# GAT kernel prologue reworked: query scores computed as an extra projection column, one fused exponential, and the query row rebuilt by a PE transpose and a DRAM broadcast

A Trainium2 kernel in raw Bass, reviewed for correctness before it was run.

## The reference

~~~python
import numpy as np
import jax
import jax.numpy as jnp
def _softmax(x, axis=-1):
    return jax.nn.softmax(x, axis=axis)
def _gelu(x):
    return jax.nn.gelu(x, approximate=True)
def _silu(x):
    return jax.nn.silu(x)
def _sigmoid(x):
    return jax.nn.sigmoid(x)
def _layernorm(x, axis=-1, eps=1e-5):
    m = jnp.mean(x, axis=axis, keepdims=True)
    v = jnp.var(x, axis=axis, keepdims=True)
    return (x - m) / jnp.sqrt(v + eps)
def _scatter_add(tgt, idx, src, axis=0):
    return tgt.at[idx].add(src)
def _segment_sum(src, seg, n):
    return jax.ops.segment_sum(src, seg, n)
kernel_name = 'mk_adj_resnorm_d1_adj_128_955b45'
def setup_inputs(seed: int = 0):
    np.random.seed(seed)
    _w = jnp.asarray
    def _rec_inputs():
        import jax
        import jax.numpy as jnp
        _gk = jax.random.key(seed)
        x = -0.000929 + 1 * jax.random.normal(jax.random.fold_in(_gk, 1), (8192, 128), jnp.float32)
        _w = (1.0 + jnp.arange(8192, dtype=jnp.float32)) ** -0.5
        _w = _w / _w.mean()
        _pij = jnp.clip(0.000976562 * _w[:, None] * _w[None, :], 0.0, 1.0)
        _a = jax.random.uniform(jax.random.fold_in(_gk, 2), (8192, 8192)) < _pij
        adj = _a.astype(jnp.int32)
        return x, adj
    x, adj = _rec_inputs()
    def _L0_gnn_setup():
        import jax, jax.numpy as jnp
        import numpy as np
        NEG_INF = -1000000000.0
        key = jax.random.key(seed)
        k1, k2, k3, k4 = jax.random.split(key, 4)
        N, Fin, Fout = (8192, 128, 128)
        h = jax.random.normal(k1, (N, Fin), dtype=jnp.float32)
        adj = jax.random.randint(k2, (N, N), 0, 2, dtype=jnp.int32)
        W = jax.random.normal(k3, (Fin, Fout), dtype=jnp.float32) * (1.0 / np.sqrt(Fin))
        a = jax.random.normal(k4, (2 * Fout,), dtype=jnp.float32) * (1.0 / np.sqrt(2 * Fout))
        return {'h': h, 'adj': adj, 'W': W, 'a': a}
    _L0_gnn_all = _L0_gnn_setup()
    _L0_gnn_in = {k: v for k, v in _L0_gnn_all.items() if k in ('W', 'a', )}
    del _L0_gnn_all
    return {
        "x": x,
        "adj": adj,
        "L0_gnn_W": _L0_gnn_in["W"],
        "L0_gnn_a": _L0_gnn_in["a"],
    }
def reference(x, adj, L0_gnn_W, L0_gnn_a):
    import jax
    import jax.numpy as jnp
    def _L0_gnn_ref(h, adj, W, a):
        import jax, jax.numpy as jnp
        import numpy as np
        NEG_INF = -1000000000.0
        Fout = W.shape[1]
        Wh = h @ W
        a1, a2 = (a[:Fout], a[Fout:])
        s_key = Wh @ a1
        s_qry = Wh @ a2
        e = jax.nn.leaky_relu(s_qry[:, None] + s_key[None, :], negative_slope=0.2)
        scores = jnp.where(adj > 0, e, jnp.float32(NEG_INF))
        attention = jax.nn.softmax(scores, axis=1)
        h_prime = attention @ Wh
        return jax.nn.elu(h_prime)
    x = _layernorm(x + _L0_gnn_ref(x, adj, L0_gnn_W, L0_gnn_a), axis=-1)
    return x
_drawn_inputs = setup_inputs
def setup_inputs(seed=0):
    import zlib
    import numpy as np
    out = dict(_drawn_inputs(seed))
    spreads = {}
    factors = {}
    for name, (base, spread) in spreads.items():
        noise = np.random.default_rng([zlib.crc32(name.encode()), seed]).standard_normal(out[name].shape)
        drawn = base * np.exp(spread * noise) if base else spread * noise
        out[name] = jnp.asarray(drawn.astype(out[name].dtype))
    for name, factor in factors.items():
        out[name] = (out[name] * factor).astype(out[name].dtype)
    return out
~~~

## The kernel before

This version passed the check below.

~~~python
from contextlib import ExitStack
import concourse.bass as bass
from concourse import mybir
def build(nc, xT, x, adjT, W, WT, a, out):
    F32, BF16, I32 = mybir.dt.float32, mybir.dt.bfloat16, mybir.dt.int32
    ALU, ACT, AX = mybir.AluOpType, mybir.ActivationFunctionType, mybir.AxisListType
    P = 128
    N, D = x.shape
    GQ = 1024
    NG = N // GQ
    T = GQ // P
    NB = N // P
    BPC = 2
    SLOTS = 4
    BPS = BPC * SLOTS
    SPG = NB // BPS
    STEPS = NG * SPG
    E = D + 1
    QC = 512
    CPQ = 4
    QUARTERS = N // (QC * CPQ)
    KPP = QC // P
    SLOPE = 0.8
    OPEN = 2.0 ** 96
    LIMIT = 2.0 ** 95
    EPS = 1e-5
    ctx = ExitStack()
    with ctx:
        def sb(name, shape, dt=F32):
            return ctx.enter_context(nc.sbuf_tensor(name, shape, dt))
        def sem(name):
            return ctx.enter_context(nc.semaphore(name))
        w_ext = sb("w_ext", [P, E])
        w_t = sb("w_t", [P, D])
        a_t = sb("a_t", [P, 2])
        wa2 = sb("wa2", [P, P])
        r_all = sb("r_all", [P, N])
        v_all = sb("v_all", [P, NB, E])
        kcol = sb("kcol", [P, NB])
        bcol = sb("bcol", [P, NB])
        ucol = sb("ucol", [P, NB])
        kmax_p = sb("kmax_p", [P, 1])
        kmax = sb("kmax", [P, 1])
        rbias = sb("rbias", [P, 1])
        xsum_q = sb("xsum_q", [P, QUARTERS])
        xsum = sb("xsum", [P, 1])
        xmean = sb("xmean", [P, P])
        wh_mean = sb("wh_mean", [P, D])
        eps = sb("eps", [P, 1])
        adj = sb("adj", [P, SLOTS, BPC * GQ], I32)
        mask = sb("mask", [P, SLOTS, BPC * GQ], BF16)
        wts = sb("wts", [P, BPS, GQ])
        x_t = wts[:, :, :].rearrange("p b q -> p (b q)")
        x_res = sb("x_res", [P, 2, GQ])
        h = sb("h", [P, GQ])
        neg = sb("neg", [P, GQ])
        y = sb("y", [P, GQ])
        o = sb("o", [P, 2, GQ])
        den = sb("den", [P, T])
        lone = sb("lone", [P, T])
        rden = sb("rden", [P, T])
        stats = sb("stats", [P, T, 6])
        msum = sb("msum", [P, T])
        mdif = sb("mdif", [P, T])
        qsum = sb("qsum", [P, T])
        mean = sb("mean", [P, T])
        var = sb("var", [P, T])
        std = sb("std", [P, T])
        rstd = sb("rstd", [P, T])
        acc = [ctx.enter_context(nc.psum_tensor(f"acc{i}", [P, T, 256], F32)) for i in range(2)]
        s_w = sem("weights_loaded")
        s_xt = [sem(f"xT_loaded{i}") for i in range(QUARTERS)]
        s_adj = [sem(f"adj_loaded{i}") for i in range(SLOTS)]
        s_wa = sem("wa_in_psum")
        s_wext = sem("w_ext_ready")
        s_whp = sem("wh_piece_in_psum")
        s_qp = sem("q_piece_in_psum")
        s_whc = sem("wh_piece_copied")
        s_qc = sem("q_piece_copied")
        s_kp = sem("kmax_of_partitions")
        s_km = sem("kmax_ready")
        s_kc = sem("kprime_ready")
        s_bu = sem("b_and_u_ready")
        s_re = sem("r_exponential_ready")
        s_v = sem("v_scaled")
        s_xm = sem("xmean_ready")
        s_mp = sem("wh_mean_in_psum")
        s_pre = sem("vector_prologue_steps")
        s_mask = sem("masks_ready")
        s_wts = sem("weight_tiles_ready")
        s_used = sem("weight_tiles_used")
        s_epi = sem("vector_epilogue_steps")
        s_neg = sem("neg_ready")
        s_exp = sem("exp_ready")
        s_var = sem("variance_ready")
        s_std = sem("std_ready")
        s_xr = [sem(f"x_res_loaded{i}") for i in range(2)]
        s_o = sem("out_tile_ready")
        s_st = [sem(f"out_stored{i}") for i in range(2)]
        block = ctx.enter_context(nc.Block())
        @block.sync
        def _(sp):
            sp.dma_start(w_t[:, :], WT).then_inc(s_w, 16)
            sp.dma_start(a_t[:, :], a).then_inc(s_w, 16)
            sp.dma_start(w_ext[:, 0:D], W).then_inc(s_w, 16)
            for i in range(QUARTERS):
                n = N // QUARTERS
                sp.dma_start(x_t[:, i * n:(i + 1) * n], xT[:, i * n:(i + 1) * n]).then_inc(s_xt[i], 16)
            for c in range(SLOTS):
                sp.dma_start(adj[:, c, :], adjT[c, :, :]).then_inc(s_adj[c], 16)
            with sp.Fori(1, STEPS) as s:
                for c in range(SLOTS):
                    sp.wait_ge(s_mask, SLOTS * s + (c - SLOTS + 1))
                    sp.dma_start(adj[:, c, :], adjT[bass.ds(SLOTS * s + c, 1), :, :].rearrange("o p n -> (o p) n"))\
                        .then_inc(s_adj[c], 16)
        @block.gpsimd
        def _(pool):
            pool.wait_ge(s_kp, 1)
            nc.gpsimd.partition_all_reduce(kmax[:, :], kmax_p[:, :], P, bass.bass_isa.ReduceOp.max).then_inc(s_km, 1)
            pool.wait_ge(s_bu, 1)
            for s in range(SPG):
                v = v_all[:, s * BPS:(s + 1) * BPS, :]
                nc.gpsimd.tensor_tensor(v, v, bcol[:, s * BPS:(s + 1) * BPS].unsqueeze(2).to_broadcast([P, BPS, E]),
                                        ALU.mult).then_inc(s_v, 1)
            xg = x.rearrange("(g t p) d -> g p t d", t=T, p=P)
            og = out.rearrange("(g t p) d -> g p t d", t=T, p=P)
            def load(par, g):
                pool.dma_start(x_res[:, par, :].rearrange("p (t d) -> p t d", d=D),
                               xg[bass.ds(g, 1), :, :, :].rearrange("o p t d -> (o p) t d")).then_inc(s_xr[par], 16)
            def store(par, g):
                pool.wait_ge(s_o, g + 1)
                pool.dma_start(og[bass.ds(g, 1), :, :, :].rearrange("o p t d -> (o p) t d"),
                               o[:, par, :].rearrange("p (t d) -> p t d", d=D)).then_inc(s_st[par], 16)
            load(0, 0)
            load(1, 1)
            with pool.Fori(0, NG // 2 - 1) as gp:
                for par in range(2):
                    store(par, 2 * gp + par)
                    pool.wait_ge(s_var, 2 * gp + (par + 1))
                    load(par, 2 * gp + (par + 2))
            for par in range(2):
                store(par, NG - 2 + par)
            for par in range(2):
                pool.wait_ge(s_st[par], 16 * (NG // 2))
        @block.scalar
        def _(act):
            for n in range(QUARTERS * CPQ):
                act.wait_ge(s_qp, n + 1)
                nc.scalar.copy(r_all[:, n * QC:(n + 1) * QC], acc[1][:, 2 * (n % 4):2 * (n % 4) + 2, :]
                               .rearrange("p t c -> p (t c)")).then_inc(s_qc, 1)
            act.wait_ge(s_kc, 1)
            nc.scalar.activation(bcol[:, :], kcol[:, :], ACT.Exp)
            nc.scalar.activation(ucol[:, :], kcol[:, :], ACT.Exp, scale=-SLOPE).then_inc(s_bu, 1)
            act.wait_ge(s_qc, QUARTERS * CPQ)
            for i in range(SLOTS):
                r = r_all[:, i * (N // SLOTS):(i + 1) * (N // SLOTS)]
                nc.scalar.activation(r, r, ACT.Exp, bias=rbias[:, :], scale=SLOPE).then_inc(s_re, 1)
            def masks(s, first=False):
                for c in range(SLOTS):
                    act.wait_ge(s_adj[c], 16 * s + 16)
                    if not first:
                        act.wait_ge(s_wts, BPS * s + (BPC * (c + 1) - BPS))
                    nc.scalar.activation(mask[:, c, :], adj[:, c, :], ACT.Relu, scale=OPEN).then_inc(s_mask, 1)
            def exp_part(g):
                act.wait_ge(s_neg, g + 1)
                nc.scalar.activation(neg[:, :], neg[:, :], ACT.Exp).then_inc(s_exp, 1)
            def std_part(g):
                act.wait_ge(s_var, g + 1)
                nc.scalar.activation(std[:, :], var[:, :], ACT.Sqrt, bias=eps[:, :]).then_inc(s_std, 1)
            masks(0, first=True)
            with act.Fori(1, SPG) as s:
                masks(s)
            with act.Fori(1, NG) as g:
                for k in range(3):
                    masks(SPG * g + k)
                exp_part(g - 1)
                masks(SPG * g + 3)
                std_part(g - 1)
                with act.Fori(4, SPG) as k:
                    masks(SPG * g + k)
            exp_part(NG - 1)
            std_part(NG - 1)
        @block.vector
        def _(dve):
            steps = [0]
            def after(ins):
                steps[0] += 1
                ins.then_inc(s_pre, 1)
                dve.wait_ge(s_pre, steps[0])
            nc.vector.memset(eps[:, :], EPS)
            dve.wait_ge(s_w, 48)
            dve.wait_ge(s_wa, 1)
            nc.vector.tensor_copy(w_ext[:, D:E], acc[0][:, 0, 0:1])
            nc.vector.tensor_copy(wa2[:, :], acc[0][:, 0, 1:2].to_broadcast([P, P])).then_inc(s_wext, 1)
            for n in range(QUARTERS * CPQ):
                dve.wait_ge(s_whp, n + 1)
                nc.vector.tensor_copy(v_all[:, n * KPP:(n + 1) * KPP, :],
                                      acc[0][:, KPP * (n % 2):KPP * (n % 2) + KPP, 0:E]).then_inc(s_whc, 1)
                if n % CPQ == CPQ - 1:
                    i = n // CPQ
                    dve.wait_ge(s_xt[i], 16)
                    after(nc.vector.reduce_sum(xsum_q[:, i:i + 1], x_t[:, i * QC * CPQ:(i + 1) * QC * CPQ], AX.X))
            dve.wait_ge(s_whc, QUARTERS * CPQ)
            nc.vector.reduce_max(kmax_p[:, :], v_all[:, :, D], AX.X).then_inc(s_kp, 1)
            after(nc.vector.reduce_sum(xsum[:, :], xsum_q[:, :], AX.X))
            nc.vector.tensor_scalar(xmean[:, :], xsum[:, 0:1].to_broadcast([P, P]), 1.0 / N, None, ALU.mult)\
                .then_inc(s_xm, 1)
            dve.wait_ge(s_km, 1)
            nc.vector.tensor_scalar(rbias[:, :], kmax[:, :], SLOPE, None, ALU.mult)
            after(nc.vector.tensor_scalar(kcol[:, :], v_all[:, :, D], kmax[:, 0:1], None, ALU.subtract))
            nc.vector.memset(v_all[:, :, D:E], 1.0).then_inc(s_kc, 1)
            dve.wait_ge(s_bu, 1)
            nc.vector.tensor_scalar(ucol[:, :], ucol[:, :], LIMIT, None, ALU.min)
            for i in range(SLOTS):
                r = r_all[:, i * (N // SLOTS):(i + 1) * (N // SLOTS)]
                dve.wait_ge(s_re, i + 1)
                nc.vector.tensor_scalar(r, r, LIMIT, None, ALU.min)
            dve.wait_ge(s_mp, 1)
            after(nc.vector.tensor_copy(wh_mean[:, :], acc[1][:, 0, 0:D]))
            def weights(g, k, first=False):
                s = SPG * g + k
                for b in range(BPS):
                    if b % BPC == 0:
                        dve.wait_ge(s_mask, SLOTS * s + (b // BPC + 1))
                    if not first:
                        dve.wait_ge(s_used, BPS * s + (b - BPS + 1))
                    nc.vector.scalar_tensor_tensor(
                        out=wts[:, b, :], in0=r_all[:, bass.ds(g * GQ, GQ)], scalar=ucol[:, bass.ds(k * BPS + b, 1)],
                        in1=mask[:, b // BPC, (b % BPC) * GQ:(b % BPC + 1) * GQ], op0=ALU.max, op1=ALU.min,
                    ).then_inc(s_wts, 1)
            EPI = 11
            def chain(g, n, ins):
                ins.then_inc(s_epi, 1)
                dve.wait_ge(s_epi, EPI * g + n)
            def tiles(ap):
                return ap.rearrange("p (t d) -> p t d", d=D)
            def wide(ap):
                return ap.unsqueeze(2).to_broadcast([P, T, D])
            def attend(g, par):
                A = acc[par]
                dve.wait_ge(s_used, NB * g + NB)
                chain(g, 1, nc.vector.tensor_scalar(lone[:, :], A[:, :, D], 0.0, None, ALU.is_equal))
                chain(g, 2, nc.vector.tensor_tensor(den[:, :], A[:, :, D], lone[:, :], ALU.add))
                chain(g, 3, nc.vector.reciprocal(rden[:, :], den[:, :]))
                nc.vector.tensor_tensor(tiles(y[:, :]), wh_mean[:, :].unsqueeze(1).to_broadcast([P, T, D]),
                                        wide(lone[:, :]), ALU.mult)
                ins = nc.vector.tensor_tensor(tiles(h[:, :]), A[:, :, 0:D], wide(rden[:, :]), ALU.mult)
                chain(g, 4, ins)
                chain(g, 5, nc.vector.tensor_tensor(h[:, :], h[:, :], y[:, :], ALU.add))
                nc.vector.tensor_scalar(neg[:, :], h[:, :], 0.0, None, ALU.min).then_inc(s_neg, 1)
            def residual(g, par, turn):
                dve.wait_ge(s_exp, g + 1)
                chain(g, 6, nc.vector.scalar_tensor_tensor(out=y[:, :], in0=h[:, :], scalar=0.0, in1=neg[:, :],
                                                           op0=ALU.max, op1=ALU.add))
                dve.wait_ge(s_xr[par], 16 * turn + 16)
                ins = nc.vector.scalar_tensor_tensor(out=y[:, :], in0=y[:, :], scalar=-1.0, in1=x_res[:, par, :],
                                                     op0=ALU.add, op1=ALU.add)
                chain(g, 7, ins)
                for t in range(T):
                    last = nc.vector.bn_stats(stats[:, t, :], y[:, t * D:(t + 1) * D])
                chain(g, 8, last)
                m_e, m_o, q_e, q_o = (stats[:, :, i] for i in (1, 4, 2, 5))
                nc.vector.tensor_tensor(msum[:, :], m_e, m_o, ALU.add)
                nc.vector.tensor_tensor(mdif[:, :], m_e, m_o, ALU.subtract)
                chain(g, 9, nc.vector.tensor_tensor(qsum[:, :], q_e, q_o, ALU.add))
                nc.vector.tensor_scalar(mean[:, :], msum[:, :], 0.5, None, ALU.mult)
                chain(g, 10, nc.vector.scalar_tensor_tensor(out=mdif[:, :], in0=mdif[:, :], scalar=0.25,
                                                            in1=mdif[:, :], op0=ALU.mult, op1=ALU.mult))
                nc.vector.scalar_tensor_tensor(out=var[:, :], in0=qsum[:, :], scalar=1.0 / D, in1=mdif[:, :],
                                               op0=ALU.mult, op1=ALU.add).then_inc(s_var, 1)
            def normalise(g, par, turn, first=False):
                dve.wait_ge(s_std, g + 1)
                chain(g, 11, nc.vector.reciprocal(rstd[:, :], std[:, :]))
                if not first:
                    dve.wait_ge(s_st[par], 16 * turn)
                for t in range(T):
                    last = nc.vector.tensor_scalar(o[:, par, t * D:(t + 1) * D], y[:, t * D:(t + 1) * D],
                                                   mean[:, t:t + 1], rstd[:, t:t + 1], ALU.subtract, ALU.mult)
                last.then_inc(s_o, 1)
            def group(g, par, turn, first=False):
                weights(g, 0)
                weights(g, 1)
                attend(g - 1, par)
                weights(g, 2)
                residual(g - 1, par, turn)
                weights(g, 3)
                normalise(g - 1, par, turn, first)
                with dve.Fori(4, SPG) as k:
                    weights(g, k)
            weights(0, 0, first=True)
            with dve.Fori(1, SPG) as k:
                weights(0, k)
            group(1, 0, 0, first=True)
            group(2, 1, 0, first=True)
            with dve.Fori(1, NG // 2 - 1) as gp:
                group(2 * gp + 1, 0, gp)
                group(2 * gp + 2, 1, gp)
            group(NG - 1, 0, NG // 2 - 1)
            attend(NG - 1, 1)
            residual(NG - 1, 1, NG // 2 - 1)
            normalise(NG - 1, 1, NG // 2 - 1)
        @block.tensor
        def _(pe):
            pe.wait_ge(s_w, 48)
            nc.tensor.matmul(acc[0][:, 0, 0:2], w_t[:, :], a_t[:, :], start=True, stop=True).then_inc(s_wa, 1)
            pe.wait_ge(s_wext, 1)
            for n in range(QUARTERS * CPQ):
                if n % CPQ == 0:
                    pe.wait_ge(s_xt[n // CPQ], 16)
                if n >= 2:
                    pe.wait_ge(s_whc, n - 1)
                for b in range(KPP):
                    c = (n * KPP + b) * P
                    last = nc.tensor.matmul(acc[0][:, KPP * (n % 2) + b, 0:E], x_t[:, c:c + P], w_ext[:, :],
                                            start=True, stop=True)
                last.then_inc(s_whp, 1)
                if n >= 4:
                    pe.wait_ge(s_qc, n - 3)
                nc.tensor.matmul(acc[1][:, 2 * (n % 4):2 * (n % 4) + 2, :].rearrange("p t c -> p (t c)"), wa2[:, :],
                                 x_t[:, n * QC:(n + 1) * QC], start=True, stop=True).then_inc(s_qp, 1)
            pe.wait_ge(s_xm, 1)
            pe.wait_ge(s_qc, QUARTERS * CPQ)
            nc.tensor.matmul(acc[1][:, 0, 0:D], xmean[:, :], w_ext[:, 0:D], start=True, stop=True).then_inc(s_mp, 1)
            def products(g, par, k, begin=False, end=False):
                s = SPG * g + k
                for b in range(BPS):
                    pe.wait_ge(s_wts, BPS * s + (b + 1))
                    for t in range(T):
                        last = nc.tensor.matmul(acc[par][:, t, 0:E], wts[:, b, t * P:(t + 1) * P],
                                                v_all[:, bass.ds(BPS * k + b, 1), :].rearrange("p o e -> p (o e)"),
                                                start=begin and b == 0 and t % 2 == 0,
                                                stop=end and b == BPS - 1, skip_group_check=True)
                    last.then_inc(s_used, 1)
            def group(g, par):
                products(g, par, 0, begin=True)
                with pe.Fori(1, SPG - 1) as k:
                    products(g, par, k)
                products(g, par, SPG - 1, end=True)
            pe.wait_ge(s_v, 1)
            products(0, 0, 0, begin=True)
            with pe.Fori(1, SPG - 1) as k:
                pe.wait_ge(s_v, k + 1)
                products(0, 0, k)
            pe.wait_ge(s_v, SPG)
            products(0, 0, SPG - 1, end=True)
            group(1, 1)
            with pe.Fori(1, NG // 2) as gp:
                for par in range(2):
                    pe.wait_ge(s_neg, 2 * gp + (par - 1))
                    group(2 * gp + par, par)
def kernel(x, adj, L0_gnn_W, L0_gnn_a):
    import numpy as np
    import concourse.bacc as bacc
    from concourse.bass_utils import run_bass_kernel_spmd
    x, adj, W, a = (np.asarray(v) for v in (x, adj, L0_gnn_W, L0_gnn_a))
    n, d = x.shape
    P, GQ, BPC = 128, 1024, 2
    adjT = adj.T.reshape(n // P // BPC, BPC, P, n // GQ, GQ).transpose(3, 0, 2, 1, 4)
    arrays = {
        "xT": np.ascontiguousarray(x.T),
        "x": np.ascontiguousarray(x),
        "adjT": np.ascontiguousarray(adjT).reshape(-1, P, BPC * GQ),
        "W": np.ascontiguousarray(W),
        "WT": np.ascontiguousarray(W.T),
        "a": np.ascontiguousarray(a.reshape(2, d).T),
    }
    nc = bacc.Bacc("TRN2", target_bir_lowering=False, num_devices=1)
    args = [nc.dram_tensor(k, v.shape, mybir.dt.from_np(v.dtype), kind="ExternalInput").ap()
            for k, v in arrays.items()]
    out = nc.dram_tensor("out", (n, d), mybir.dt.float32, kind="ExternalOutput").ap()
    build(nc, *args, out)
    return run_bass_kernel_spmd(nc, [arrays], core_ids=[0]).results[0]["out"]
~~~

## The change

The prologue no longer computes the query score replicated over 128 partitions with a second set of matmuls and a full-width exponential. `w_ext` gains a second score column, so one matmul per block yields Wh, the key score and the query score. All three exponents are packed in `cols` and go through one Exp. The query factor is then transposed on the PE against an identity, written to DRAM as a row and broadcast into `r_all` by two DMAs. The sums over x move to ScalarE through `accum_out`, and the Wh pieces rotate over both PSUM accumulators.

~~~diff
--- before.py
+++ after.py
@@ -1,8 +1,8 @@
 from contextlib import ExitStack
 import concourse.bass as bass
 from concourse import mybir
-def build(nc, xT, x, adjT, W, WT, a, out):
+def build(nc, xT, x, adjT, W, WT, a, r_dram, out):
     F32, BF16, I32 = mybir.dt.float32, mybir.dt.bfloat16, mybir.dt.int32
     ALU, ACT, AX = mybir.AluOpType, mybir.ActivationFunctionType, mybir.AxisListType
     P = 128
     N, D = x.shape
@@ -15,12 +15,12 @@
     BPS = BPC * SLOTS
     SPG = NB // BPS
     STEPS = NG * SPG
     E = D + 1
-    QC = 512
-    CPQ = 4
-    QUARTERS = N // (QC * CPQ)
-    KPP = QC // P
+    KPP = 4
+    QUARTERS = 4
+    XQ = N // QUARTERS
+    PIECES = NB // KPP
     SLOPE = 0.8
     OPEN = 2.0 ** 96
     LIMIT = 2.0 ** 95
     EPS = 1e-5
@@ -29,20 +29,19 @@
         def sb(name, shape, dt=F32):
             return ctx.enter_context(nc.sbuf_tensor(name, shape, dt))
         def sem(name):
             return ctx.enter_context(nc.semaphore(name))
-        w_ext = sb("w_ext", [P, E])
+        w_ext = sb("w_ext", [P, D + 2])
         w_t = sb("w_t", [P, D])
         a_t = sb("a_t", [P, 2])
-        wa2 = sb("wa2", [P, P])
+        ident = sb("ident", [P, P])
         r_all = sb("r_all", [P, N])
-        v_all = sb("v_all", [P, NB, E])
-        kcol = sb("kcol", [P, NB])
-        bcol = sb("bcol", [P, NB])
-        ucol = sb("ucol", [P, NB])
+        v_all = sb("v_all", [P, NB, D + 2])
+        cols = sb("cols", [P, 3, NB])
+        bcol, ucol, rcol = (cols[:, i, :] for i in range(3))
+        r_rows = sb("r_rows", [NB, P])
         kmax_p = sb("kmax_p", [P, 1])
         kmax = sb("kmax", [P, 1])
-        rbias = sb("rbias", [P, 1])
         xsum_q = sb("xsum_q", [P, QUARTERS])
         xsum = sb("xsum", [P, 1])
         xmean = sb("xmean", [P, P])
         wh_mean = sb("wh_mean", [P, D])
@@ -68,21 +67,27 @@
         std = sb("std", [P, T])
         rstd = sb("rstd", [P, T])
         acc = [ctx.enter_context(nc.psum_tensor(f"acc{i}", [P, T, 256], F32)) for i in range(2)]
         s_w = sem("weights_loaded")
+        s_eps = sem("eps_ready")
         s_xt = [sem(f"xT_loaded{i}") for i in range(QUARTERS)]
         s_adj = [sem(f"adj_loaded{i}") for i in range(SLOTS)]
         s_wa = sem("wa_in_psum")
         s_wext = sem("w_ext_ready")
         s_whp = sem("wh_piece_in_psum")
-        s_qp = sem("q_piece_in_psum")
         s_whc = sem("wh_piece_copied")
-        s_qc = sem("q_piece_copied")
+        s_id = sem("identity_steps")
+        s_xs = sem("xT_quarter_summed")
         s_kp = sem("kmax_of_partitions")
         s_km = sem("kmax_ready")
-        s_kc = sem("kprime_ready")
+        s_kc = sem("exponents_ready")
+        s_one = sem("ones_column_ready")
         s_bu = sem("b_and_u_ready")
-        s_re = sem("r_exponential_ready")
+        s_rc = sem("r_column_ready")
+        s_rp = sem("r_rows_in_psum")
+        s_rr = sem("r_rows_ready")
+        s_rd = sem("r_in_dram")
+        s_r = [sem(f"r_broadcast{i}") for i in range(2)]
         s_v = sem("v_scaled")
         s_xm = sem("xmean_ready")
         s_mp = sem("wh_mean_in_psum")
         s_pre = sem("vector_prologue_steps")
@@ -96,32 +101,44 @@
         s_std = sem("std_ready")
         s_xr = [sem(f"x_res_loaded{i}") for i in range(2)]
         s_o = sem("out_tile_ready")
         s_st = [sem(f"out_stored{i}") for i in range(2)]
+        def wh_piece(n):
+            return acc[n // 2 % 2][:, KPP * (n % 2):KPP * (n % 2) + KPP, 0:D + 2]
         block = ctx.enter_context(nc.Block())
         @block.sync
         def _(sp):
             sp.dma_start(w_t[:, :], WT).then_inc(s_w, 16)
             sp.dma_start(a_t[:, :], a).then_inc(s_w, 16)
             sp.dma_start(w_ext[:, 0:D], W).then_inc(s_w, 16)
             for i in range(QUARTERS):
-                n = N // QUARTERS
-                sp.dma_start(x_t[:, i * n:(i + 1) * n], xT[:, i * n:(i + 1) * n]).then_inc(s_xt[i], 16)
+                sp.dma_start(x_t[:, i * XQ:(i + 1) * XQ], xT[:, i * XQ:(i + 1) * XQ]).then_inc(s_xt[i], 16)
             for c in range(SLOTS):
                 sp.dma_start(adj[:, c, :], adjT[c, :, :]).then_inc(s_adj[c], 16)
+            sp.wait_ge(s_rr, 1)
+            sp.dma_start(r_dram.rearrange("(b p) -> b p", p=P), r_rows[:, :]).then_inc(s_rd, 16)
+            sp.wait_ge(s_rd, 16)
+            for i, (lo, hi) in enumerate([(0, GQ), (GQ, N)]):
+                sp.dma_start(r_all[:, lo:hi], r_dram[lo:hi].unsqueeze(0).to_broadcast([P, hi - lo]))\
+                    .then_inc(s_r[i], 16)
             with sp.Fori(1, STEPS) as s:
                 for c in range(SLOTS):
                     sp.wait_ge(s_mask, SLOTS * s + (c - SLOTS + 1))
                     sp.dma_start(adj[:, c, :], adjT[bass.ds(SLOTS * s + c, 1), :, :].rearrange("o p n -> (o p) n"))\
                         .then_inc(s_adj[c], 16)
         @block.gpsimd
         def _(pool):
+            nc.gpsimd.memset(ident[:, :], 0.0).then_inc(s_id, 1)
+            pool.wait_ge(s_id, 1)
+            nc.gpsimd.affine_select(out=ident[:, :], in_=ident[:, :], compare_op=ALU.not_equal, fill=1.0, base=0,
+                                    pattern=[[-1, P]], channel_multiplier=1).then_inc(s_id, 1)
             pool.wait_ge(s_kp, 1)
             nc.gpsimd.partition_all_reduce(kmax[:, :], kmax_p[:, :], P, bass.bass_isa.ReduceOp.max).then_inc(s_km, 1)
+            pool.wait_ge(s_one, 1)
             pool.wait_ge(s_bu, 1)
             for s in range(SPG):
-                v = v_all[:, s * BPS:(s + 1) * BPS, :]
-                nc.gpsimd.tensor_tensor(v, v, bcol[:, s * BPS:(s + 1) * BPS].unsqueeze(2).to_broadcast([P, BPS, E]),
+                v = v_all[:, s * BPS:(s + 1) * BPS, 0:E]
+                nc.gpsimd.tensor_tensor(v, v, cols[:, 0, s * BPS:(s + 1) * BPS].unsqueeze(2).to_broadcast([P, BPS, E]),
                                         ALU.mult).then_inc(s_v, 1)
             xg = x.rearrange("(g t p) d -> g p t d", t=T, p=P)
             og = out.rearrange("(g t p) d -> g p t d", t=T, p=P)
             def load(par, g):
@@ -143,21 +160,16 @@
             for par in range(2):
                 pool.wait_ge(s_st[par], 16 * (NG // 2))
         @block.scalar
         def _(act):
-            for n in range(QUARTERS * CPQ):
-                act.wait_ge(s_qp, n + 1)
-                nc.scalar.copy(r_all[:, n * QC:(n + 1) * QC], acc[1][:, 2 * (n % 4):2 * (n % 4) + 2, :]
-                               .rearrange("p t c -> p (t c)")).then_inc(s_qc, 1)
-            act.wait_ge(s_kc, 1)
-            nc.scalar.activation(bcol[:, :], kcol[:, :], ACT.Exp)
-            nc.scalar.activation(ucol[:, :], kcol[:, :], ACT.Exp, scale=-SLOPE).then_inc(s_bu, 1)
-            act.wait_ge(s_qc, QUARTERS * CPQ)
-            for i in range(SLOTS):
-                r = r_all[:, i * (N // SLOTS):(i + 1) * (N // SLOTS)]
-                nc.scalar.activation(r, r, ACT.Exp, bias=rbias[:, :], scale=SLOPE).then_inc(s_re, 1)
-            def masks(s, first=False):
-                for c in range(SLOTS):
+            act.wait_ge(s_eps, 1)
+            nc.scalar.activation(std[:, 0:1], eps[:, :], ACT.Exp)
+            for i in range(QUARTERS):
+                act.wait_ge(s_xt[i], 16)
+                nc.scalar.activation(mask[:, i, :], x_t[:, i * XQ:(i + 1) * XQ], ACT.Copy,
+                                     accum_out=xsum_q[:, i:i + 1]).then_inc(s_xs, 1)
+            def masks(s, first=False, slots=range(SLOTS)):
+                for c in slots:
                     act.wait_ge(s_adj[c], 16 * s + 16)
                     if not first:
                         act.wait_ge(s_wts, BPS * s + (BPC * (c + 1) - BPS))
                     nc.scalar.activation(mask[:, c, :], adj[:, c, :], ACT.Relu, scale=OPEN).then_inc(s_mask, 1)
@@ -166,9 +178,13 @@
                 nc.scalar.activation(neg[:, :], neg[:, :], ACT.Exp).then_inc(s_exp, 1)
             def std_part(g):
                 act.wait_ge(s_var, g + 1)
                 nc.scalar.activation(std[:, :], var[:, :], ACT.Sqrt, bias=eps[:, :]).then_inc(s_std, 1)
-            masks(0, first=True)
+            act.wait_ge(s_xs, QUARTERS)
+            masks(0, first=True, slots=range(2))
+            act.wait_ge(s_kc, 1)
+            nc.scalar.activation(cols[:, :, :], cols[:, :, :], ACT.Exp).then_inc(s_bu, 1)
+            masks(0, first=True, slots=range(2, SLOTS))
             with act.Fori(1, SPG) as s:
                 masks(s)
             with act.Fori(1, NG) as g:
                 for k in range(3):
@@ -186,36 +202,32 @@
             def after(ins):
                 steps[0] += 1
                 ins.then_inc(s_pre, 1)
                 dve.wait_ge(s_pre, steps[0])
-            nc.vector.memset(eps[:, :], EPS)
+            nc.vector.memset(eps[:, :], EPS).then_inc(s_eps, 1)
             dve.wait_ge(s_w, 48)
             dve.wait_ge(s_wa, 1)
-            nc.vector.tensor_copy(w_ext[:, D:E], acc[0][:, 0, 0:1])
-            nc.vector.tensor_copy(wa2[:, :], acc[0][:, 0, 1:2].to_broadcast([P, P])).then_inc(s_wext, 1)
-            for n in range(QUARTERS * CPQ):
+            nc.vector.tensor_copy(w_ext[:, D:D + 2], acc[0][:, 0, 0:2]).then_inc(s_wext, 1)
+            for n in range(PIECES):
                 dve.wait_ge(s_whp, n + 1)
-                nc.vector.tensor_copy(v_all[:, n * KPP:(n + 1) * KPP, :],
-                                      acc[0][:, KPP * (n % 2):KPP * (n % 2) + KPP, 0:E]).then_inc(s_whc, 1)
-                if n % CPQ == CPQ - 1:
-                    i = n // CPQ
-                    dve.wait_ge(s_xt[i], 16)
-                    after(nc.vector.reduce_sum(xsum_q[:, i:i + 1], x_t[:, i * QC * CPQ:(i + 1) * QC * CPQ], AX.X))
-            dve.wait_ge(s_whc, QUARTERS * CPQ)
+                nc.vector.tensor_copy(v_all[:, n * KPP:(n + 1) * KPP, :], wh_piece(n)).then_inc(s_whc, 1)
+            dve.wait_ge(s_whc, PIECES)
             nc.vector.reduce_max(kmax_p[:, :], v_all[:, :, D], AX.X).then_inc(s_kp, 1)
+            dve.wait_ge(s_xs, QUARTERS)
             after(nc.vector.reduce_sum(xsum[:, :], xsum_q[:, :], AX.X))
             nc.vector.tensor_scalar(xmean[:, :], xsum[:, 0:1].to_broadcast([P, P]), 1.0 / N, None, ALU.mult)\
                 .then_inc(s_xm, 1)
             dve.wait_ge(s_km, 1)
-            nc.vector.tensor_scalar(rbias[:, :], kmax[:, :], SLOPE, None, ALU.mult)
-            after(nc.vector.tensor_scalar(kcol[:, :], v_all[:, :, D], kmax[:, 0:1], None, ALU.subtract))
-            nc.vector.memset(v_all[:, :, D:E], 1.0).then_inc(s_kc, 1)
+            nc.vector.tensor_scalar(bcol, v_all[:, :, D], kmax[:, 0:1], None, ALU.subtract)
+            nc.vector.tensor_scalar(ucol, v_all[:, :, D], kmax[:, 0:1], -SLOPE, ALU.subtract, ALU.mult)
+            nc.vector.tensor_scalar(rcol, v_all[:, :, D + 1], kmax[:, 0:1], SLOPE, ALU.add, ALU.mult)\
+                .then_inc(s_kc, 1)
+            dve.wait_ge(s_kc, 1)
+            nc.vector.memset(v_all[:, :, D:E], 1.0).then_inc(s_one, 1)
             dve.wait_ge(s_bu, 1)
-            nc.vector.tensor_scalar(ucol[:, :], ucol[:, :], LIMIT, None, ALU.min)
-            for i in range(SLOTS):
-                r = r_all[:, i * (N // SLOTS):(i + 1) * (N // SLOTS)]
-                dve.wait_ge(s_re, i + 1)
-                nc.vector.tensor_scalar(r, r, LIMIT, None, ALU.min)
+            nc.vector.tensor_scalar(cols[:, 1:3, :], cols[:, 1:3, :], LIMIT, None, ALU.min).then_inc(s_rc, 1)
+            dve.wait_ge(s_rp, 1)
+            nc.vector.tensor_copy(r_rows[:, :], acc[1][0:NB, T // 2, 0:P]).then_inc(s_rr, 1)
             dve.wait_ge(s_mp, 1)
             after(nc.vector.tensor_copy(wh_mean[:, :], acc[1][:, 0, 0:D]))
             def weights(g, k, first=False):
                 s = SPG * g + k
@@ -286,11 +298,13 @@
                 weights(g, 3)
                 normalise(g - 1, par, turn, first)
                 with dve.Fori(4, SPG) as k:
                     weights(g, k)
+            dve.wait_ge(s_r[0], 16)
             weights(0, 0, first=True)
             with dve.Fori(1, SPG) as k:
                 weights(0, k)
+            dve.wait_ge(s_r[1], 16)
             group(1, 0, 0, first=True)
             group(2, 1, 0, first=True)
             with dve.Fori(1, NG // 2 - 1) as gp:
                 group(2 * gp + 1, 0, gp)
@@ -303,32 +317,31 @@
         def _(pe):
             pe.wait_ge(s_w, 48)
             nc.tensor.matmul(acc[0][:, 0, 0:2], w_t[:, :], a_t[:, :], start=True, stop=True).then_inc(s_wa, 1)
             pe.wait_ge(s_wext, 1)
-            for n in range(QUARTERS * CPQ):
-                if n % CPQ == 0:
-                    pe.wait_ge(s_xt[n // CPQ], 16)
-                if n >= 2:
-                    pe.wait_ge(s_whc, n - 1)
+            for n in range(PIECES):
+                if n % (PIECES // QUARTERS) == 0:
+                    pe.wait_ge(s_xt[n // (PIECES // QUARTERS)], 16)
+                if n >= 4:
+                    pe.wait_ge(s_whc, n - 3)
                 for b in range(KPP):
                     c = (n * KPP + b) * P
-                    last = nc.tensor.matmul(acc[0][:, KPP * (n % 2) + b, 0:E], x_t[:, c:c + P], w_ext[:, :],
+                    last = nc.tensor.matmul(wh_piece(n)[:, b, :], x_t[:, c:c + P], w_ext[:, :],
                                             start=True, stop=True)
                 last.then_inc(s_whp, 1)
-                if n >= 4:
-                    pe.wait_ge(s_qc, n - 3)
-                nc.tensor.matmul(acc[1][:, 2 * (n % 4):2 * (n % 4) + 2, :].rearrange("p t c -> p (t c)"), wa2[:, :],
-                                 x_t[:, n * QC:(n + 1) * QC], start=True, stop=True).then_inc(s_qp, 1)
+            pe.wait_ge(s_whc, PIECES)
             pe.wait_ge(s_xm, 1)
-            pe.wait_ge(s_qc, QUARTERS * CPQ)
             nc.tensor.matmul(acc[1][:, 0, 0:D], xmean[:, :], w_ext[:, 0:D], start=True, stop=True).then_inc(s_mp, 1)
+            pe.wait_ge(s_id, 2)
+            pe.wait_ge(s_rc, 1)
+            nc.tensor.matmul(acc[1][0:NB, T // 2, 0:P], rcol, ident[:, :], start=True, stop=True).then_inc(s_rp, 1)
             def products(g, par, k, begin=False, end=False):
                 s = SPG * g + k
                 for b in range(BPS):
                     pe.wait_ge(s_wts, BPS * s + (b + 1))
                     for t in range(T):
                         last = nc.tensor.matmul(acc[par][:, t, 0:E], wts[:, b, t * P:(t + 1) * P],
-                                                v_all[:, bass.ds(BPS * k + b, 1), :].rearrange("p o e -> p (o e)"),
+                                                v_all[:, bass.ds(BPS * k + b, 1), 0:E].rearrange("p o e -> p (o e)"),
                                                 start=begin and b == 0 and t % 2 == 0,
                                                 stop=end and b == BPS - 1, skip_group_check=True)
                     last.then_inc(s_used, 1)
             def group(g, par):
@@ -367,6 +380,7 @@
     nc = bacc.Bacc("TRN2", target_bir_lowering=False, num_devices=1)
     args = [nc.dram_tensor(k, v.shape, mybir.dt.from_np(v.dtype), kind="ExternalInput").ap()
             for k, v in arrays.items()]
     out = nc.dram_tensor("out", (n, d), mybir.dt.float32, kind="ExternalOutput").ap()
-    build(nc, *args, out)
+    r_dram = nc.dram_tensor("r_row", (n,), mybir.dt.float32, kind="Internal").ap()
+    build(nc, *args, r_dram, out)
     return run_bass_kernel_spmd(nc, [arrays], core_ids=[0]).results[0]["out"]
~~~

## The check

The check is the build for the chip, then a run in the instruction-level simulator with its race detector on. The run must end, and the outputs must be finite and agree with the reference within bounds. The ways it can end:

A. it passes
B. a data race: two accesses to the same memory (SBUF, PSUM or DRAM) that nothing orders, a PSUM bank conflict among them
C. a semaphore race: a wait that different increments can meet, or an increment or clear that is not ordered with a wait and can change what the wait sees
D. deadlock or hang: instructions wait on each other for ever, whether the build finds the cycle, the simulator stops, or the run times out
E. NaN or inf turns up in an output or on the way
F. wrong values: finite, but they differ from the reference by more than the check allows
G. a read of memory that was never written or still holds another tile's data, or an access out of bounds
H. the build refuses the kernel: no space, an operand or instruction that the hardware rules do not allow, or a check of the builder such as low-precision accumulation
I. the chip stops the program with an error

## The review, before the run

The main loop is almost untouched, so the risk is in the new prologue and in its hand-over to `weights` and `products`.

**PSUM rotation.** `wh_piece(n)` visits acc0 t0-3, acc0 t4-7, acc1 t0-3 and acc1 t4-7, which is two whole banks each. Piece n reuses the space of piece n-4. `pe.wait_ge(s_whc, n - 3)` requires n-3 copies, which includes piece n-4. DVE reads and PE writes therefore never share a bank. Before the first piece, `s_wext` protects the two-column result in acc0.

**Later PSUM uses.** `pe.wait_ge(s_whc, PIECES)` precedes the mean matmul in acc1 t=0. The transpose goes to `T // 2` = t4, which starts 4096 bytes in, two banks away from the mean. Its start flag, which the Trainium skill's PSUM page says clears bits over a whole bank, cannot touch the mean. Group 1 writes acc1 only after `s_wts` values that DVE posts after both copies.

**`x_t` aliasing `wts`.** The readers are PE and now ScalarE. DVE's first `weights` call follows waits on `s_whp` up to 16 and on `s_xs` at 4, so both readers are finished. The xT loads are ordered through PE's `s_xt` waits.

**`mask` as scratch for the Copy.** Four quarters of 2048 elements fit four slots of 2048. `act.wait_ge(s_xs, QUARTERS)` orders these writes, and the dummy write to `std`, before the real masks. The accumulator output is fp32.

**`cols`.** DVE writes three slices and the last increments `s_kc`. ScalarE exponentiates in place and posts `s_bu`. DVE clamps slices 1:3 while Pool reads slice 0, which are disjoint bytes. PE reads `rcol` after `s_rc`. DVE's own `ucol` reads follow `s_rp`, which depends on `s_rc`.

**Ones column.** The memset waits for `s_kc`, so all readers of the score column are done. Pool waits for `s_one` as well as `s_bu`, which is needed because the memset no longer precedes the Exp.

**Identity.** The memset, the `s_id` wait and `affine_select` with `not_equal` and fill 1.0 leave ones where p-j=0. PE waits for 2.

**Transpose layout.** out[b,p] = rcol[p,b], a [64,128] result. `"(b p) -> b p"` writes node b*128+p, which matches c = (n*KPP+b)*P. All 8192 elements are written.

**DRAM round trip.** SP waits for `s_rr`, stores, waits for `s_rd` at 16, then issues both broadcasts. The skill's DMA page says only the full increment orders a dependent DMA, and that is what is waited for. Each broadcast has its own semaphore. Group 0 uses only `r_all[:, 0:1024]`, under `s_r[0]`. `s_r[1]` is awaited before group 1.

**Deadlock.** SP now blocks on `s_rr` before loading step 1. That chain runs DVE, PE, DVE, ScalarE's Exp, masks 0-1, adj slots 0-1. Those slots are queued before the block, so there is no cycle. Step-0 masks still post four increments in slot order.

**Numerics.** The exponents are k-kmax, -0.8(k-kmax) and 0.8(q+kmax), the same as before. k and q have a standard deviation near 0.7, so the values stay small. The clamp precedes the transpose, so no inf meets a zero.

**Space and shapes.** SBUF is about 181 KB per partition, under the roughly 208 KiB usable on the skill's SBUF page. PSUM is exactly eight banks. The products slice `0:E` of a 130-wide row is merged with a size-1 dim. The old `"o p t d -> (o p) t d"` already merged a size-1 dim with an unequal stride. No removed name (`kcol`, `rbias`, `wa2`, `s_qc`) is still used.

**Least trusted places.** These are `ACT.Copy` with `accum_out` into uninitialised `xsum_q`, and the re-slicing of the AP `ucol` with a dynamic `bass.ds`. The first is a documented accumulator output. The second follows dynamic slices of APs already in use, such as `xg[bass.ds(g, 1), ...]`.

Chances: A 88%, B 3%, C 1%, D 1%, E 1%, F 2%, G 1%, H 3%, I 0%.

Forecast: A

## The result

The version passed the check.

## An earlier try

An earlier version of this change failed with a data race:

~~~text
RaceCondition: Single-core race (core 0)
WRITE(mask) without proper synchronization with prior op WRITE(mask) which is Activation instruction #2, but this WRITE is only synchronized with Activation instructions through #0.
Prior Instruction I-183 : ACT Activation wait:S[xT_loaded0]>=16 out=[dt.bfloat16@mask_set+6144:[[8192, 128], [1, 2048]], dt.float32@xsum_q_set:[[4, 128], [1, 1]]] in=[dt.float32@wts_set:[[8192, 128], [1, 2048]], 0, 1, 0] func=ActivationFunctionType.Copy  update:S[xT_quarter_summed]++1
Current Instruction I-185 : ACT Activation wait:S[xT_loaded1]>=16 out=[dt.bfloat16@mask_set+6144:[[8192, 128], [1, 2048]], dt.float32@xsum_q_set+1:[[4, 128], [1, 1]]] in=[dt.float32@wts_set+2048:[[8192, 128], [1, 2048]], 0, 1, 0] func=ActivationFunctionType.Copy  update:S[xT_quarter_summed]++1
~~~

From that version to this one:

~~~diff
--- before.py
+++ after.py
@@ -79,7 +79,8 @@
         s_xs = sem("xT_quarter_summed")
         s_kp = sem("kmax_of_partitions")
         s_km = sem("kmax_ready")
-        s_kc = sem("kprime_ready")
+        s_kc = sem("exponents_ready")
+        s_one = sem("ones_column_ready")
         s_bu = sem("b_and_u_ready")
         s_rc = sem("r_column_ready")
         s_rp = sem("r_rows_in_psum")
@@ -132,6 +133,7 @@
                                     pattern=[[-1, P]], channel_multiplier=1).then_inc(s_id, 1)
             pool.wait_ge(s_kp, 1)
             nc.gpsimd.partition_all_reduce(kmax[:, :], kmax_p[:, :], P, bass.bass_isa.ReduceOp.max).then_inc(s_km, 1)
+            pool.wait_ge(s_one, 1)
             pool.wait_ge(s_bu, 1)
             for s in range(SPG):
                 v = v_all[:, s * BPS:(s + 1) * BPS, 0:E]
@@ -163,7 +165,7 @@
             nc.scalar.activation(std[:, 0:1], eps[:, :], ACT.Exp)
             for i in range(QUARTERS):
                 act.wait_ge(s_xt[i], 16)
-                nc.scalar.activation(mask[:, SLOTS - 1, :], x_t[:, i * XQ:(i + 1) * XQ], ACT.Copy,
+                nc.scalar.activation(mask[:, i, :], x_t[:, i * XQ:(i + 1) * XQ], ACT.Copy,
                                      accum_out=xsum_q[:, i:i + 1]).then_inc(s_xs, 1)
             def masks(s, first=False, slots=range(SLOTS)):
                 for c in slots:
@@ -177,6 +179,7 @@
             def std_part(g):
                 act.wait_ge(s_var, g + 1)
                 nc.scalar.activation(std[:, :], var[:, :], ACT.Sqrt, bias=eps[:, :]).then_inc(s_std, 1)
+            act.wait_ge(s_xs, QUARTERS)
             masks(0, first=True, slots=range(2))
             act.wait_ge(s_kc, 1)
             nc.scalar.activation(cols[:, :, :], cols[:, :, :], ACT.Exp).then_inc(s_bu, 1)
@@ -216,8 +219,10 @@
             dve.wait_ge(s_km, 1)
             nc.vector.tensor_scalar(bcol, v_all[:, :, D], kmax[:, 0:1], None, ALU.subtract)
             nc.vector.tensor_scalar(ucol, v_all[:, :, D], kmax[:, 0:1], -SLOPE, ALU.subtract, ALU.mult)
-            nc.vector.tensor_scalar(rcol, v_all[:, :, D + 1], kmax[:, 0:1], SLOPE, ALU.add, ALU.mult)
-            nc.vector.memset(v_all[:, :, D:E], 1.0).then_inc(s_kc, 1)
+            nc.vector.tensor_scalar(rcol, v_all[:, :, D + 1], kmax[:, 0:1], SLOPE, ALU.add, ALU.mult)\
+                .then_inc(s_kc, 1)
+            dve.wait_ge(s_kc, 1)
+            nc.vector.memset(v_all[:, :, D:E], 1.0).then_inc(s_one, 1)
             dve.wait_ge(s_bu, 1)
             nc.vector.tensor_scalar(cols[:, 1:3, :], cols[:, 1:3, :], LIMIT, None, ALU.min).then_inc(s_rc, 1)
             dve.wait_ge(s_rp, 1)
~~~

## Why

The riskiest places hold for separate reasons.

**`mask` as scratch.** The four ScalarE Copies write `mask[:, i, :]`, one slot each, so no two share bytes. The earlier try settles why this matters. There, both Copies in the report wrote `mask_set+6144`, slot 3, with only `S[xT_loaded...]` waits between them. The detector stopped with "WRITE(mask) without proper synchronization". Program order on one engine did not satisfy it.

The Relu masks then overwrite the same slots. `act.wait_ge(s_xs, QUARTERS)` orders them: each Copy adds one, nothing else increments `s_xs`, so 4 means all four have finished. By the same rule, leaving that line out should race on slot 0 (not run on its own).

**Ones column.** `bcol` and `ucol` read `v_all[:, :, D]`, and the memset overwrites it. `rcol`, the last of the three, posts `s_kc`, and `dve.wait_ge(s_kc, 1)` stands before the memset. Pool needs `pool.wait_ge(s_one, 1)` too, because `s_kc`, which `s_bu` follows, is now posted before the memset, so `s_bu` no longer implies the memset. The earlier try had neither wait. There the memset itself posted `s_kc`, so `s_bu` still covered Pool, but nothing stood between the three reads and the memset. Its report names one race, on `mask`, so it does not show whether that missing wait would have been flagged.

**PSUM pieces.** Piece n reuses the two banks of piece n-4. `pe.wait_ge(s_whc, n - 3)` asks for n-3 copies, which are pieces 0 to n-4. One fewer would let PE write a bank that DVE still reads (not run). The transpose at `T // 2` starts 4 × 1024 = 4096 bytes into `acc[1]`, two banks past the mean, so its start flag spares the mean.

**DRAM row.** SP waits for `s_rr`, stores, waits for `s_rd` at 16, then broadcasts. Group 0 needs only columns 0 to 1023, under `s_r[0]`. `s_r[1]` comes before group 1. The row order agrees: `"(b p) -> b p"` puts node 128·b + p where the matmul index `c` puts it.

**No cycle.** In SP's code the adj loads for step 0 come first, then the `s_rr` wait and broadcasts, then the step loop. Had the loop come first, its s=2, c=0 trip would wait for `s_mask` at 5. That needs `masks(1)`, which waits for `s_wts` at 2, which needs `weights`, which waits for `s_r[0]`. SP would never reach that broadcast (not run).

**Sums over x.** `accum_out` fills columns of `xsum_q` that nothing wrote before. The pass rules that out in the simulator, since the check also fails on NaN met on the way.

The evidence does not settle which of the unreported waits the detector strictly requires, nor whether the prologue became faster.

## On a chip

The simulator pass does not show how Exp, the accumulator output and the DRAM round trip behave on silicon, and no chip run is shown. The Trainium skill's DMA page supports the wait for 16 on `s_rd` as proof that the row has landed. Its activation-table page reports the accumulator output as measured on trn2 and gives Exp a loose error budget.

## The review in hindsight

The forecast was right. The step that bears on the earlier try is the scratch check: "Four quarters of 2048 elements fit four slots of 2048", followed by the `s_xs` wait that "orders these writes". That is the region where the earlier try failed. The ones-column paragraph also gave the correct reason for `s_one`: the memset no longer precedes the Exp.

One real gap is in the explanation. The review noted that the quarters fit the slots, but did not say that separate slots are what keep the Copies from racing with each other, since no wait stands between them except those on `s_xt`.

The two places it trusted least both held. The analogy offered for `ucol` was loose, because `xg` is a DRAM view while `ucol` is a slice of an SBUF tensor. The successful build and run close that point.

## What to carry to other kernels

When a ScalarE scratch output is thrown away, treat it as a real write: give each instruction its own region, a wait or an explicit drain, even on one engine, because the race detector flagged two Activation writes to the same slot. Order every scratch write before the buffer's proper use, as the wait for all four `s_xs` increments does here. When an overwrite moves to a different semaphore, recheck every consumer that the old semaphore covered implicitly. For a DMA that reads what another wrote, check that the wait covers the first DMA's full increment of 16, and that no other DMA in flight on that semaphore can supply part of the count, as the Trainium skill's DMA page warns.
